# A change to a kernel

A Trainium2 kernel in raw Bass. Each change is traced through the code before it is run; then its result is given, and at the end why.

## The inputs

From the reference program:

~~~python
kernel_name = 'mk_recurrent_d2_jaxref_r8_12aa4e'
~~~

The reference program's inputs, by name, type and shape:

~~~text
L0_attn_x: float32 [1, 2048, 128]
L0_attn_Wq: float32 [128, 128]
L0_attn_bq: float32 [128]
L0_attn_Wk: float32 [128, 32]
L0_attn_bk: float32 [32]
L0_attn_Wv: float32 [128, 32]
L0_attn_bv: float32 [32]
L0_attn_ln_g: float32 [128]
L0_attn_ln_b: float32 [128]
L0_attn_Wo: float32 [128, 128]
L0_attn_bo: float32 [128]
L0_ffn_gate_W: float32 [128, 8]
L0_ffn_W1: float32 [8, 128, 64]
L0_ffn_b1: float32 [8, 64]
L0_ffn_W2: float32 [8, 64, 128]
L0_ffn_b2: float32 [8, 128]
L0_ffn_Ws1: float32 [128, 64]
L0_ffn_bs1: float32 [64]
L0_ffn_Ws2: float32 [64, 128]
L0_ffn_bs2: float32 [128]
L0_ffn_route_scale: float32 []
L1_attn_Wq: float32 [128, 128]
L1_attn_bq: float32 [128]
L1_attn_Wk: float32 [128, 128]
L1_attn_bk: float32 [128]
L1_attn_Wv: float32 [128, 128]
L1_attn_bv: float32 [128]
L1_attn_Wo: float32 [128, 128]
L1_attn_bo: float32 [128]
L1_ffn_router_w: float32 [64, 128]
L1_ffn_w_gate: float32 [64, 128, 96]
L1_ffn_w_up: float32 [64, 128, 96]
L1_ffn_w_down: float32 [64, 96, 128]
L1_ffn_ws_gate_up: float32 [128, 192]
L1_ffn_ws_down: float32 [96, 128]
~~~

## The kernel

This version passes the check below. Parts that the changes do not touch are left out, as marked.

~~~python
import numpy as np
import concourse.bass as bass
from concourse import mybir
from contextlib import ExitStack
FP32 = mybir.dt.float32
BF16 = mybir.dt.bfloat16
I32 = mybir.dt.int32
U32 = mybir.dt.uint32
ALU = mybir.AluOpType
ACT = mybir.ActivationFunctionType
AX = mybir.AxisListType
P = 128
T = 2048
D = 128
NT = T // P
CH = 512
NC = T // CH
TPC = CH // P
H = 16
HD = D // H
KV0 = 4
NG = 4
HPG = H // NG
VW = HD + 1
E0, F0 = 8, 64
E1, F1, TOPK, CAP = 64, 96, 8, 64
NJ = E1 // 2
JB = 4
ROUNDS = CAP // 8
EPT = P // 8
QPR = E1 // EPT
MP = NT // 2
UB = 4
NPW = 3
NU = H * NC * MP
V2 = VW * VW
LN_EPS = 1e-5
MASKED = -1e30
YAT_TOP = 1.1
YAT_A = 2.1 * 2.1
YAT_B = 2 * 2.1 - YAT_TOP
IN_SHAPES = {
# ... lines 43 to 50 left out
def two_layers(nc, ins, out, scratch, lin, slot_out):
    ctx = ExitStack()
    with ctx:
        def sb(name, shape, dt=FP32):
            return ctx.enter_context(nc.sbuf_tensor(name, shape, dt))
        def sem(name):
            return ctx.enter_context(nc.semaphore(name))
        bank = [ctx.enter_context(nc.psum_tensor(f"bank{i}", [P, CH], FP32)) for i in range(4)]
        pair_bank = [ctx.enter_context(nc.psum_tensor(f"pair_bank{i}", [P, 2, CH], FP32)) for i in range(2)]
        X = sb("X", [P, NT, D])
        XN = sb("XN", [P, NT, D])
        XNT = sb("XNT", [P, T])
        QFT = sb("QFT", [P, H // 2, T], BF16)
        KFT = sb("KFT", [P, H // 2, T], BF16)
        Q32 = sb("Q32", [P, NT, D])
        K32 = sb("K32", [P, NT, D])
        VA = sb("VA", [P, NT, H * VW + 32 - VW])
        WORK = sb("WORK", [P, 2, HPG * 2 * CH])
        SG = sb("SG", [P, NT, D])
        AO = Q32
# ... lines 71 to 84 left out
        OT = nrm[:, 0:2, :]
# ... lines 86 to 103 left out
        GC = sb("GC", [1, H * VW])
        work = WORK[:, :, :].rearrange("p a b -> p (a b)")
        workb = work.bitcast(BF16)
        QF = workb[:, 0:8192].rearrange("p (b t n) -> p b t n", b=2, t=TPC)
        KF = workb[:, 8192:16384].rearrange("p (b t n) -> p b t n", b=2, t=TPC)
        NM = E0 * F0 // P + 1
# ... lines 110 to 112 left out
        HT = lambda c, m: ht_slots[c % 2 * NM + m]
        MF = sb("MF", [P, TPC, 2, P], BF16)
        MX = sb("MX", [P, 2, HPG * TPC, NC])
# ... lines 116 to 119 left out
        xn = XN[:].rearrange("p t n -> p (t n)")
        split_rest = [XN[:, 0:2 * TPC, :], XNT[:, 0:2 * CH].rearrange("p (t n) -> p t n", n=D)]
        PW = work[:, 0:NPW * UB * CH].rearrange("p (b u n) -> p b u n", b=NPW, u=UB)
        NUM = work[:, NPW * UB * CH:].rearrange("p (t h n) -> p t h n", t=NT, h=H)
        DEN = nrm[:, 3, 0:NT * H].rearrange("p (t h) -> p t h", h=H)
        TS = nrm[0:V2, 0:2, :]
        a0, a1, a2 = np.cumsum([0, 2 * CH, 2 * TPC * V2]).tolist()
        UCOPY = XNT[:, a0:a1].rearrange("p (b n) -> p b n", b=2)
        TT = XNT[:, a1:a2].rearrange("p (b n) -> p b n", b=2)
        MM = xn[:, 0:2 * MP * V2].rearrange("p (b m n) -> p b m n", b=2, m=MP)
        MT = xn[:, 2 * MP * V2:3 * MP * V2].rearrange("p (m n) -> p m n", m=MP)
        LROW = iota[:, 0:H * V2].rearrange("p (h n) -> p h n", h=H)
        LG, RP, MK, EX = (work[:, T + i * NT * E1:T + (i + 1) * NT * E1].rearrange("p (t e) -> p t e", t=NT) for i in range(4))
        MX8 = sb("MX8", [P, NT, 8])
        SC = work[0:E1, NJ * (D + E1):NJ * (D + E1) + T]
        IOD = work[0:E1, 0:T]
        TK = sb("TK", [E1, CAP])
        TOK = sb("TOK", [P, NJ])
        IDX = sb("IDX", [P, NJ], I32)
        WS = sb("WS", [P, NJ])
        WT = sb("WT", [E1, CAP])
        AR = sb("AR", [E1, 2, EPT, 8])
# ... lines 142 to 146 left out
        CODE = early_qft[:, 0:NT * E1].rearrange("p (t e) -> p t e", e=E1)
        VALID = early_qft[:, NT * E1:2 * NT * E1].rearrange("p (t e) -> p t e", e=E1)
        MKB = early_qft[:, 2 * NT * E1:2 * NT * E1 + NT * E1 // 2].bitcast(BF16).rearrange("p (t e) -> p t e", e=E1)
        GPD = TOPK // 2
        GY = wgu0[:].rearrange("p (b k n) -> p b k n", b=3, k=GPD)
        WSEL = work[:, NJ * (D + E1):NJ * (D + E1) + ROUNDS * E1].rearrange("p (r q a) -> p r q a", r=ROUNDS, q=QPR)
        YW = XNT[:, 2 * CH:4 * CH].rearrange("p (b j n) -> p b j n", b=2, j=JB)
        SQ = work[:, NJ * (D + E1) + T // 2:NJ * (D + E1) + T // 2 + CH]
        GX = work[:, 0:NJ * (D + E1)].rearrange("p (j n) -> p j n", j=NJ)
        XBT = KFT[:, :, :].rearrange("p a b -> p (a b)").bitcast(FP32)[:, 0:NJ * P].rearrange("p (j n) -> p j n", j=NJ)
        HH = XN[:].rearrange("p t n -> p (t n)")[0:F1, :].rearrange("p (b n) -> p b n", b=4)
        SHH = SG[:].rearrange("p t n -> p (t n)")[0:F1, :]
        later_kft = KFT[:, :, :].rearrange("p a b -> p (a b)").bitcast(FP32)[:, NJ * P:2 * NJ * P]
        later_qft = QFT[:, :, :].rearrange("p a b -> p (a b)").bitcast(FP32)[:, H // 4 * T - 2 * 2 * JB * D:]
        NGU, NDN = 2 * 2 * JB * F1, 2 * JB * D
        wgu = [m.rearrange("p (w h j f) -> p w h j f", w=2, h=2, j=JB) for m in (
            wgu0[:], later_kft[:, 0:NGU], later_kft[:, NGU:2 * NGU])]
        wdn = [m[0:F1].rearrange("p (h j n) -> p h j n", h=2, j=JB) for m in (
            later_qft[:, 0:NDN], later_qft[:, NDN:2 * NDN], later_kft[:, 2 * NGU:2 * NGU + NDN])]
        def sems(*names):
            return {n: sem(n) for n in names}
        S = sems(
            "consts", "selectors", "dve_step", "pool_step", "out_stored",
            "moe_rows_out", "linear_out", "linear_in")
        weights_in = [sem(f"weights_in{c}") for c in range(3)]
        x_in = [sem(f"x_in{c}") for c in range(NC)]
        gu_in = [sem(f"gate_up_in{c}") for c in range(3)]
        dn_in = [sem(f"down_in{c}") for c in range(3)]
        y_stored = [sem(f"y_stored{c}") for c in range(2)]
        outputs_in = [sem(f"outputs_in{c}") for c in range(3)]
        gathered = [sem(f"gathered{c}") for c in range(ROUNDS)]
        L = [
# ... lines 179 to 184 left out
        F = sems("gates_psum", "sig_ready", "gates_ready", "gateT_psum", "gateT_ready", "h_psum", "h_act",
                 "gsel_psum", "h_gated", "ffn_silu")
        M = sems("max_scores", "max_done", "minus_max", "mT_psum", "m_rows_a", "m_rows_b")
        R = sems("logits_psum", "logits_evac", "shifted", "exp_ready", "route_ready", "maskT_psum", "score_ready",
# ... lines 189 to 191 left out
        Y = sems("distances", "copied", "product", "logs", "inverse", "sums", "sums_evac", "sumsT", "sumsT_evac",
# ... lines 193 to 200 left out
        NJB = NJ // JB
        WEIGHTS = [
# ... lines 203 to 216 left out
        STEPS = [(c, g) for c in range(NC) for g in range(NG)]
        def causal_units(c):
            full = [[(2 * m, 0, CH), (2 * m + 1, CH, CH)] for m in range(TPC * c // 2)]
            b = TPC * c
            return full + [[(b, 0, CH), (b + 1, CH, CH - P), (b + 3, 2 * CH - P, P)], [(b + 2, 0, CH - 2 * P)]]
        def yat_units(c):
            return [[(2 * m, 0, CH), (2 * m + 1, CH, CH)] for m in range(NT // 2)]
        UNITS = [causal_units, yat_units]
        KSTEPS = [[(n, k) for n, (c, g) in enumerate(STEPS) for k in range(len(UNITS[l](c)))] for l in range(2)]
        width_of = lambda unit: unit[-1][1] + unit[-1][2]
        N_KSTEPS = [len(k) for k in KSTEPS]
        def scores(l, ks):
            return HPG * ks
        MAXIMA = [[(hd, i, kc) for hd in range(HPG) for i in range(TPC) for kc in range(c + 1)] for c, g in STEPS]
        MAX_BASE = np.cumsum([0] + [len(m) for m in MAXIMA]).tolist()
        PIECES = (("logits", 0), ("logits", 1), ("values", 0), ("values", 1), ("logits", 2), ("values", 2),
                  ("logits", 3), ("values", 3))
        NPC = len(PIECES)
        KS_WIDTH = [width_of(UNITS[0](STEPS[n][0])[k]) for n, k in KSTEPS[0]]
        PIECE_WIDTH = [KS_WIDTH[ks] if what == "logits" else KS_WIDTH[max(ks - 1, 0)]
                       for ks in range(len(KSTEPS[0])) for what, _ in PIECES]
        FIRST_KS = [ks for ks, (n, k) in enumerate(KSTEPS[0]) if k == 0] + [len(KSTEPS[0])]
        def maxima_plan():
            plan, done, first = [], MAX_BASE[1], 0
            for n in range(len(STEPS) - 1):
                end = NPC * (FIRST_KS[n + 1] - 1) + 2
                total, at = sum(PIECE_WIDTH[first:end]), 0
                for piece in range(first, end):
                    at += PIECE_WIDTH[piece]
                    plan.append(MAX_BASE[n + 1] + len(MAXIMA[n + 1]) * at // total)
                first = end
            return plan + [MAX_BASE[-1]] * (NPC * len(KSTEPS[0]) - len(plan))
        MAX_PLAN = maxima_plan()
        MAX_OF = [(n, i) for n, m in enumerate(MAXIMA) for i in range(len(m))]
        SPLIT_AFTER = (3, 5)
        REFINE_AFTER, SCALE_AFTER, RANKS_AFTER, SHARED_AFTER, LINEAR_AFTER = 0, 1, 1, (4, 5), 6
        hidden_step = lambda c, m: NM * c + m + max(0, c - 1)
        down_step = lambda c: NM * min(c + 2, NC) + c
        H_STEPS = down_step(NC - 1) + 1
        ACT_KEYS = (1, 2)
# ... lines 257 to 272 left out
            def store_outputs(b):
                sp.wait_ge(R["y_weighted"], b + 1)
                for h in range(2):
                    sp.dma_start(slot_out_rows[:, h * NJ + b * JB:h * NJ + (b + 1) * JB, :],
                                 YW[h * CAP:(h + 1) * CAP, b % 2]).then_inc(y_stored[b % 2], 16)
# ... lines 278 to 303 left out
        def _(pool):
            n_pool = [0]
            def step(ins_):
                n_pool[0] += 1
                ins_.then_inc(S["pool_step"], 1)
                pool.wait_ge(S["pool_step"], n_pool[0])
# ... lines 310 to 422 left out
            def pair_matrices(h):
                if h >= 1:
                    pool.wait_ge(Y["matrices"], h)
                if h >= 2:
                    pool.wait_ge(Y["sums"], NC * MP * (h - 1))
                V3 = VA[:, :, h * VW:(h + 1) * VW].rearrange("p (m b) j -> p m b j", b=2)
                K3 = K32[:, :, h * HD:(h + 1) * HD].rearrange("p (m b) i -> p m b i", b=2)
# ... lines 430 to 435 left out
                step(last)
                pool.tensor_tensor(MM[:, h % 2], MM[:, h % 2], MT, ALU.add).then_inc(Y["matrices"], 1)
            def combine(i):
                h, c = divmod(i, NC)
# ... lines 440 to 450 left out
                pool.tensor_tensor(NUM[:, ts, h, :], t_[:, :, 0, 0:HD], t_[:, :, HD, 0:HD], ALU.add)
                pool.tensor_tensor(DEN[:, ts, h], t_[:, :, 0, HD], t_[:, :, HD, HD], ALU.add).then_inc(Y["combined"], 1)
            def gather_outputs(i):
                t, half = divmod(i, 2)
                for k in range(GPD):
                    pool.indirect_dma_start(
                        out=GY[:, i % 3, k, :], out_offset=None, in_=slot_out[:, :],
                        in_offset=bass.IndirectOffsetOnAxis(ap=slot_rows[:, t, half * GPD + k:half * GPD + k + 1].bitcast(U32), axis=0),
                    ).then_inc(outputs_in[i % 3], 16)
            def add_outputs(i):
                t = i // 2
                pool.wait_ge(outputs_in[i % 3], 16 * GPD * (i // 3 + 1))
                step(pool.tensor_tensor(GY[:, i % 3, 0:2], GY[:, i % 3, 0:2], GY[:, i % 3, 2:4], ALU.add))
                step(pool.tensor_tensor(GY[:, i % 3, 0], GY[:, i % 3, 0], GY[:, i % 3, 1], ALU.add))
                step(pool.tensor_tensor(SG[:, t, :], SG[:, t, :], GY[:, i % 3, 0], ALU.add))
# ... lines 466 to 483 left out
        def _(act):
            def norm(l):
                act.wait_ge(L[l]["var_ready"], 1)
                act.activation(nrm[:, 1, 0:NT], nrm[:, 0, 0:NT], ACT.Sqrt).then_inc(L[l]["std_ready"], 1)
                for c in range(NC):
                    act.wait_ge(L[l]["xnT_psum"], c + 1)
                    act.copy(XNT[:, c * CH:(c + 1) * CH], bank[c % 2][:]).then_inc(L[l]["xnT_ready"], 1)
            def evacuate_qkv(l, scale, nk, tiles, src_of):
                for t in tiles:
                    src = src_of(t)
                    act.wait_ge(L[l]["proj_psum"], t + 1)
                    act.activation(Q32[:, t, :], src[:, 0:D], ACT.Copy, scale=scale)
                    act.copy(K32[:, t, 0:nk * HD], src[:, D:D + nk * HD])
                    act.copy(VA[:, t, 0:nk * VW].rearrange("p (h n) -> p h n", n=VW)[:, :, 0:HD],
                             src[:, D + nk * HD:D + 2 * nk * HD].rearrange("p (h n) -> p h n", n=HD)).then_inc(L[l]["qkv_evac"], 1)
            def evacuate_features(l, c):
                for t in range(c * TPC, (c + 1) * TPC):
                    act.wait_ge(L[l]["featT_psum"], t + 1)
                    src = pair_bank[t % 2][:, 0, :].bitcast(BF16).rearrange("p (a n) -> p a n", n=P)
                    last = act.copy(QFT[:, :, t * P:(t + 1) * P], src)
                    if l == 1 and c in ACT_KEYS:
                        last = act.copy(KFT[:, :, t * P:(t + 1) * P],
                                        pair_bank[t % 2][:, 1, :].bitcast(BF16).rearrange("p (a n) -> p a n", n=P))
                    last.then_inc(L[l]["qfeat_evac"], 1)
            def duplicates(c):
                act.wait_ge(L[1]["staged"], c + 1)
                q = QF[:, c % 2].rearrange("p t (h n) -> p (t h) n", n=64)
                act.copy(q[:, :, 16:24], q[:, :, 8:16])
                act.copy(q[:, :, 32:40], q[:, :, 8:16]).then_inc(N1["dup_queries"], 1)
            norm(0)
            act.wait_ge(F["gates_psum"], 1)
# ... lines 515 to 518 left out
            for c in range(NC):
                act.wait_ge(F["gateT_psum"], c + 1)
                act.copy(gateT[0:E0, c * CH:(c + 1) * CH], bank[c % 2][0:E0, :]).then_inc(F["gateT_ready"], 1)
            def ffn_out(c):
                i = down_step(c)
                act.wait_ge(F["h_psum"], i + 1)
                act.copy(SG[:, c * TPC:(c + 1) * TPC, :], bank[i % 2][:].rearrange("p (t n) -> p t n", n=D)).then_inc(F["h_act"], 1)
            for c in range(NC + 1):
                for m in range(NM if c < NC else 0):
# ... lines 528 to 532 left out
                if c >= 1:
                    ffn_out(c - 1)
                    evacuate_features(0, c - 1)
            act.preload_act_table_set("natural_log_exp_and_others")
            def m_rows(n):
                c, g = STEPS[n]
                act.wait_ge(M["mT_psum"], n + 1)
                src = bank[3][:, :].bitcast(BF16).rearrange("p (a n) -> p a n", n=CH)
                act.copy(QFT[0:2, 2 * g:2 * g + 2, c * CH:(c + 1) * CH], src[0:2]).then_inc(M["m_rows_a"], 1)
            m_rows(0)
            for ks, (n, k) in enumerate(KSTEPS[0]):
                c, g = STEPS[n]
                w = width_of(UNITS[0](c)[k])
                for hd in range(HPG):
                    if hd == 3 and k == len(UNITS[0](c)) - 1 and n + 1 < len(STEPS):
                        m_rows(n + 1)
                    u = HPG * ks + hd
                    act.wait_ge(L[0]["scores"], u + 1)
                    if ks >= 2 and hd == 0:
                        act.wait_ge(L[0]["sums"], ks - 1)
                    act.activation(WORK[:, ks % 2, hd * 2 * CH:hd * 2 * CH + w],
                                   pair_bank[u % 2][:].rearrange("p a b -> p (a b)")[:, 0:w],
                                   ACT.Exp).then_inc(L[0]["probs"], 1)
            def end_layer(l):
                for c in range(NC):
                    act.wait_ge(L[l]["lnT_psum"], c + 1)
                    if l == 0:
                        act.activation(XNT[:, c * CH:(c + 1) * CH], bank[c % 2][:], ACT.Identity, bias=ln_b[:],
                                       scale=ln_g[:]).then_inc(L[l]["lnT_ready"], 1)
                    else:
                        act.copy(XNT[:, c * CH:(c + 1) * CH], bank[c % 2][:]).then_inc(L[l]["lnT_ready"], 1)
            act.wait_ge(L[0]["ao_ready"], len(STEPS) + 1)
            act.activation(nrm[:, 1, 0:NT], nrm[:, 0, 0:NT], ACT.Sqrt).then_inc(L[0]["std_ready"], 1)
            act.activation(SG[:], SG[:], ACT.Silu).then_inc(F["ffn_silu"], 1)
            end_layer(0)
            norm(1)
            for b in range(2):
                act.wait_ge(R["logits_psum"], b + 1)
                act.copy(LG[:, 8 * b:8 * b + 8, :], bank[b][:].rearrange("p (t e) -> p t e", e=E1)).then_inc(R["logits_evac"], 1)
            pair_side = lambda t: pair_bank[t % 2][:, 0, :]
            evacuate_qkv(1, 1.0, H, range(0, 8), pair_side)
# ... lines 574 to 576 left out
            def shared_silu(c):
                act.wait_ge(R["sh_psum"], c + 1)
                if c >= 2:
                    act.wait_ge(R["sh_ready"], c - 1)
                act.activation(HH[:, c % 2, :], pair_bank[c % 2][0:F1, 0, :], ACT.Silu).then_inc(R["sh_silu"], 1)
# ... lines 582 to 584 left out
            for b in range(NJB):
                act.wait_ge(R["xbT_psum"], b + 1)
                act.copy(XBT[:, b * JB:(b + 1) * JB, :].rearrange("p j n -> p (j n)"), bank[2 + b % 2][:]).then_inc(R["xbT_ready"], 1)
            shared_silu(2)
            shared_silu(3)
            act.wait_ge(N1["qk_sq"], 1)
            act.activation(nrm[:, 1, :], nrm[:, 0, :], ACT.Sqrt).then_inc(N1["qk_norm"], 1)
            for b in range(NJB):
# ... lines 593 to 598 left out
                if b >= 2:
                    act.wait_ge(R["y_psum"], b - 1)
                act.copy(HH[:, 2 + b % 2, :], pair_bank[b % 2][0:F1, 1, :]).then_inc(R["silu_ready"], 1)
                if b == SPLIT_AFTER[0] + 2:
                    duplicates(0)
                if b in SHARED_AFTER:
                    for c in range(2 * SHARED_AFTER.index(b), 2 * SHARED_AFTER.index(b) + 2):
                        act.wait_ge(R["shared_psum"], c + 1)
                        act.copy(SG[:, c * TPC:(c + 1) * TPC, :], bank[c % 2][:].rearrange("p (t n) -> p t n", n=D)).then_inc(R["shared_evac"], 1)
            duplicates(1)
            for c in range(NC):
# ... lines 610 to 613 left out
            def evacuate_pair_sums(i):
                act.wait_ge(Y["sums"], MP * (i + 1))
                if i >= 2:
                    act.wait_ge(Y["sumsT"], i - 1)
                act.copy(TS[:, i % 2, :], bank[i % 2][0:V2, :]).then_inc(Y["sums_evac"], 1)
            def evacuate_transposed(i):
                act.wait_ge(Y["sumsT"], i + 1)
                if i >= 2:
                    act.wait_ge(Y["combined"], i - 1)
                act.copy(TT[:, i % 2, :], bank[2 + i % 2][:, 0:TPC * V2]).then_inc(Y["sumsT_evac"], 1)
            NB = NU // UB
            BPI = MP // UB
# ... lines 626 to 643 left out
        def _(dve):
            n_dve = [0]
            def step(ins_):
                n_dve[0] += 1
                ins_.then_inc(S["dve_step"], 1)
                dve.wait_ge(S["dve_step"], n_dve[0])
            def inverse_std(l, ready_sem, ready_value, first):
                n = NT
                dve.wait_ge(ready_sem, ready_value)
                refine(n, 0.0)
            def refine(n, add):
                v, s, r, y = (nrm[:, i, 0:n] for i in range(4))
                step(dve.tensor_scalar(s, s, 1e-30, None, ALU.max))
                step(dve.reciprocal(r, s))
                step(dve.tensor_tensor(y, v, r, ALU.mult))
                step(dve.tensor_tensor(y, y, s, ALU.add))
                step(dve.tensor_scalar(y, y, 0.5, add, ALU.mult, ALU.add))
                step(dve.reciprocal(y, y))
            def stats(src, l, c):
                for t in range(c * TPC, (c + 1) * TPC):
                    last = dve.bn_stats(st[:, t, :], src[:, t, :])
                step(last)
                for t in range(c * TPC, (c + 1) * TPC):
                    last = dve.bn_aggr(mv[:, t, :], st[:, t, :])
                step(last)
            def layernorm(l, src, dst, var_sem, std_wait, done_sem):
                step(dve.tensor_scalar(nrm[:, 0, 0:NT], mv[:, :, 1], LN_EPS, None, ALU.add))
                dve.sem_inc(var_sem, 1)
                dve.wait_ge(L[l]["std_ready"], std_wait)
                refine(NT, 0.0)
                for t in range(NT):
                    last = dve.tensor_scalar(dst[:, t, :], src[:, t, :], mv[:, t, 0:1], nrm[:, 3, t:t + 1],
                                             ALU.subtract, ALU.mult)
                    if t % TPC == TPC - 1:
                        last.then_inc(done_sem, 1)
# ... lines 679 to 700 left out
            def evacuate_kfeatures(l, nk, c):
                for t in range(c * TPC, (c + 1) * TPC):
                    dve.wait_ge(L[l]["featT_psum"], t + 1)
                    src = pair_bank[t % 2][:, 1, :].bitcast(BF16)[:, 0:nk * 64].rearrange("p (a n) -> p a n", n=P)
                    if l == 0:
                        dve.tensor_copy(KFT[0:64, 0:nk:2, t * P:(t + 1) * P], src[0:64])
                        dve.tensor_copy(KFT[64:128, 1:nk:2, t * P:(t + 1) * P], src[64:128]).then_inc(L[l]["kfeat_evac"], 1)
                    else:
                        dve.tensor_copy(KFT[:, 0:nk // 2, t * P:(t + 1) * P], src).then_inc(L[l]["kfeat_evac"], 1)
# ... lines 710 to 728 left out
            dve.tensor_tensor(gatew[:], small[:, :, 16:24],
                              nrm[:, 1, 0:NT].unsqueeze(2).to_broadcast([P, NT, E0]), ALU.mult).then_inc(F["gates_ready"], 1)
            dve.wait_ge(L[0]["qkv_evac"], NT)
            for c in range(NC):
                for m in range(NM - 1):
                    i = (NM - 1) * c + m
                    dve.wait_ge(F["h_act"], hidden_step(c, m) + 1)
                    dve.wait_ge(F["gsel_psum"], i + 1)
                    dve.tensor_tensor(HT(c, m), HT(c, m), bank[2 + i % 2][:], ALU.mult).then_inc(F["h_gated"], 1)
                split_features(0, KV0, c)
                if c >= 1:
                    evacuate_kfeatures(0, KV0, c - 1)
            evacuate_kfeatures(0, KV0, NC - 1)
            def maxima(lo, hi):
                for u in range(lo, hi):
                    n, i = MAX_OF[u]
                    hd, qt, kc = MAXIMA[n][i]
                    c, g = STEPS[n]
                    w = CH if kc < c else (qt + 1) * P
                    dve.wait_ge(M["max_scores"], u + 1)
                    dve.reduce_max(MX[:, n % 2, hd * TPC + qt, kc:kc + 1], bank[u % 2][:, 0:w], AX.X).then_inc(M["max_done"], 1)
            def minus_max(n):
                c, g = STEPS[n]
                dve.wait_ge(M["max_done"], MAX_BASE[n + 1])
                m32 = small[:, 0, 0:16]
                m3 = m32.rearrange("p (a b) -> p a b", a=HPG)
                step(dve.tensor_reduce(m32, MX[:, n % 2, :, 0:c + 1], axis=AX.X, op=ALU.max))
                step(dve.tensor_scalar(m32, m32, -1.0, None, ALU.mult))
                if n >= 1:
                    dve.wait_ge(M["mT_psum"], n)
                hi = MF[:].rearrange("p t a (e n) -> p (a e) t n", n=64)
                step(dve.tensor_copy(hi[:, :, :, 0], m3))
                dve.tensor_tensor(hi[:, :, :, 1], m3, hi[:, :, :, 0], ALU.subtract).then_inc(M["minus_max"], 1)
            def max_rows(n):
                c, g = STEPS[n]
                dve.wait_ge(M["mT_psum"], n + 1)
                src = bank[3][:, :].bitcast(BF16).rearrange("p (a n) -> p a n", n=CH)
                dve.tensor_copy(QFT[64:66, 2 * g:2 * g + 2, c * CH:(c + 1) * CH], src[64:66]).then_inc(M["m_rows_b"], 1)
            def evacuate_sums(l, n):
                dve.wait_ge(L[l]["sums"], sum(1 for m, _ in KSTEPS[l] if m <= n))
                if n >= 2:
                    dve.wait_ge(L[l]["sumsT"], n - 1)
                dve.tensor_copy(OT[:, n % 2, :], bank[2][:]).then_inc(L[l]["sums_evac"], 1)
            def normalize(l, n):
                c, g = STEPS[n]
                dve.wait_ge(L[l]["sumsT"], n + 1)
                src = bank[3][:].rearrange("p (t h n) -> p t h n", t=TPC, n=32)
                den = small[:, 1, 0:16].rearrange("p (t h) -> p t h", t=TPC)
                if l == 0:
                    step(dve.reciprocal(den, src[:, :, :, HD]))
                else:
                    step(dve.tensor_scalar(den, src[:, :, :, HD], 1e-6, None, ALU.add))
                    step(dve.reciprocal(den, den))
                dst = AO[:, c * TPC:(c + 1) * TPC, g * 32:(g + 1) * 32].rearrange("p t (h n) -> p t h n", n=HD)
                dve.tensor_tensor(dst, src[:, :, :, 0:HD], den.unsqueeze(3).to_broadcast([P, TPC, HPG, HD]),
                                  ALU.mult).then_inc(L[l]["ao_ready"], 1)
            maxima(0, MAX_BASE[1])
            minus_max(0)
            max_rows(0)
            for n in range(len(STEPS) + 1):
                first = NPC * FIRST_KS[n]
                done = MAX_PLAN[first - 1] if n >= 1 else MAX_BASE[1]
                if n < len(STEPS):
                    maxima(done, MAX_PLAN[first + NPC - 2])
                if n >= 1:
                    evacuate_sums(0, n - 1)
                if n < len(STEPS):
                    maxima(MAX_PLAN[first + NPC - 2], MAX_PLAN[first + NPC])
                if n >= 1:
                    normalize(0, n - 1)
                if n == len(STEPS) - 1:
                    dve.wait_ge(L[0]["ao_ready"], n)
                    for c in range(NC - 1):
                        stats(AO, 0, c)
                if n + 1 < len(STEPS):
                    last = NPC * (FIRST_KS[n + 1] - 1)
                    maxima(MAX_PLAN[first + NPC], MAX_BASE[n + 2])
# ... lines 806 to 809 left out
            def add_branches(l):
                for c in range(NC):
                    ts = slice(c * TPC, (c + 1) * TPC)
                    dve.wait_ge(L[l]["y_psum"], c + 1)
                    dve.tensor_tensor(AO[:, ts, :], bank[2 + c % 2][:].rearrange("p (t n) -> p t n", n=D), SG[:, ts, :],
                                      ALU.mult).then_inc(L[l]["y_used"], 1)
                    dve.wait_ge(L[l]["y_used"], c + 1)
                    dve.tensor_tensor(X[:, ts, :], X[:, ts, :], AO[:, ts, :], ALU.add).then_inc(L[l]["x_done"], 1)
                    if l == 0:
                        dve.wait_ge(L[0]["x_done"], c + 1)
                        stats(X, 1, c)
            dve.wait_ge(L[0]["ao_ready"], len(STEPS))
            stats(AO, 0, NC - 1)
            layernorm(0, AO, AO, L[0]["ao_ready"], 2, L[0]["ao_ready"])
# ... lines 824 to 828 left out
            def squares():
                dve.wait_ge(L[1]["qkv_evac"], NT)
                for i, src in enumerate(flat):
                    for c in range(NC):
                        at = i * n1 + c * TPC * H
                        step(dve.tensor_tensor(SQ, src[:, c * CH:(c + 1) * CH], src[:, c * CH:(c + 1) * CH], ALU.mult))
                        step(dve.tensor_reduce(nrm[:, 0, at:at + TPC * H], SQ.rearrange("p (a n) -> p a n", n=HD), axis=AX.X, op=ALU.add))
                dve.sem_inc(N1["qk_sq"], 1)
            def scale_queries_keys():
                for i, (src, sign) in enumerate(zip(flat, (1.0, -1.0))):
                    s3 = src.rearrange("p (a n) -> p a n", n=HD)
                    dve.scalar_tensor_tensor(s3, s3, sign, nrm[:, 3, i * n1:(i + 1) * n1].unsqueeze(2).to_broadcast([P, n1, HD]),
                                             ALU.mult, ALU.mult).then_inc(N1["qk_scaled"], 1)
                dve.wait_ge(N1["qk_scaled"], 2)
            def find_slot_rows():
                for half in range(2):
                    ts = slice(half * NT // 2, (half + 1) * NT // 2)
                    rank = bank[half][:].rearrange("p (t e) -> p t e", e=E1)
                    dve.wait_ge(R["rank_psum"], half + 1)
                    dve.scalar_tensor_tensor(VALID[:, ts], rank, CAP + 0.5, MKB[:, ts], ALU.is_le, ALU.mult)
                    step(dve.tensor_tensor(CODE[:, ts], rank, expert_base[:].unsqueeze(1).to_broadcast([P, NT // 2, E1]), ALU.add))
                    step(dve.tensor_tensor(CODE[:, ts], CODE[:, ts], VALID[:, ts], ALU.mult))
                for t in range(NT):
                    last = dve.max(MX8[:, t, :], CODE[:, t, :])
                step(last)
                dve.tensor_copy(slot_rows[:], MX8[:]).then_inc(R["rows_ready"], 1)
# ... lines 855 to 860 left out
            step(last)
            dve.tensor_tensor(EX, LG, MX8[:, :, 0:1].to_broadcast([P, NT, E1]), ALU.subtract).then_inc(R["shifted"], 1)
            step(dve.tensor_tensor(MK, LG, RP, ALU.not_equal))
            dve.wait_ge(R["exp_ready"], 1)
            step(dve.tensor_tensor(EX, EX, MK, ALU.mult))
            step(dve.tensor_reduce(nrm[:, 0, 0:NT], EX, axis=AX.X, op=ALU.add))
            step(dve.reciprocal(nrm[:, 1, 0:NT], nrm[:, 0, 0:NT]))
            dve.tensor_tensor(EX, EX, nrm[:, 1, 0:NT].unsqueeze(2).to_broadcast([P, NT, E1]), ALU.mult).then_inc(R["route_ready"], 1)
            dve.wait_ge(S["selectors"], 1)
            step(dve.tensor_scalar(IOD, iota[0:E1, :], -1.0, float(T), ALU.mult, ALU.add))
# ... lines 871 to 875 left out
            def round_indices(r):
                dve.wait_ge(R["slotT_psum"], r + 1)
                cols = slice(r * QPR, (r + 1) * QPR)
                step(dve.tensor_scalar(TOK[:, cols], bank[r % 2][:, 0:QPR], -1.0, float(T), ALU.mult, ALU.add))
                dve.tensor_scalar(IDX[:, cols], TOK[:, cols], float(T - 1), None, ALU.min).then_inc(R["idx_ready"], 1)
            for r in range(ROUNDS):
                step(dve.max(TK[:, 8 * r:8 * r + 8], SC))
                dve.tensor_tensor(AR[:, r % 2], TK[:, 8 * r:8 * r + 8].unsqueeze(1).to_broadcast([E1, EPT, 8]), expert_row[:],
                                  ALU.mult).then_inc(R["slots_ready"], 1)
                if r < ROUNDS - 1:
                    step(dve.match_replace(SC, TK[:, 8 * r:8 * r + 8], SC, 0.0))
# ... lines 887 to 889 left out
            for c in range(NC):
# ... lines 891 to 893 left out
                dve.tensor_tensor(SHH[:, c * CH:(c + 1) * CH], pair_bank[c % 2][0:F1, 1, :],
                                  HH[:, c % 2, :], ALU.mult).then_inc(R["sh_ready"], 1)
            for r in range(ROUNDS):
                dve.wait_ge(gathered[r], 16 * QPR)
# ... lines 898 to 906 left out
            for b in range(NJB):
# ... lines 908 to 910 left out
                dve.tensor_tensor(YW[:, b % 2], bank[2 + b % 2][:].rearrange("p (j n) -> p j n", n=D),
                                  WS[:, b * JB:(b + 1) * JB].unsqueeze(2).to_broadcast([P, JB, D]), ALU.mult).then_inc(R["y_weighted"], 1)
                if b == REFINE_AFTER:
                    dve.wait_ge(N1["qk_norm"], 1)
# ... lines 915 to 922 left out
            dve.tensor_copy(G32[:], bank[0][:, 0:H * VW])
            dve.tensor_scalar(GC[:], bank[1][0:1, 0:H * VW], -YAT_B, None, ALU.mult).then_inc(N1["g_ready"], 1)
            for c in range(NC):
                if c not in ACT_KEYS:
                    evacuate_kfeatures(1, H, c)
                if c + 2 < NC:
                    split_features(1, H, c + 2)
            for u in range(NU):
                dve.wait_ge(Y["distances"], u + 1)
                if u % UB == 0 and u // UB >= NPW:
                    dve.wait_ge(Y["sums"], UB * (u // UB - NPW + 1))
                dve.tensor_copy(UCOPY[:, u % 2, :], pair_bank[u % 2][:, 1, :]).then_inc(Y["copied"], 1)
                dve.wait_ge(Y["copied"], u + 1)
                dve.tensor_tensor(PW[:, (u // UB) % NPW, u % UB, :], pair_bank[u % 2][:, 0, :], UCOPY[:, u % 2, :],
                                  ALU.mult).then_inc(Y["product"], 1)
            dve.wait_ge(Y["combined"], NU // MP)
            step(dve.tensor_scalar(DEN, DEN, 1e-6, None, ALU.add))
            step(dve.reciprocal(DEN, DEN))
            dve.tensor_tensor(AO[:].rearrange("p t (h n) -> p t h n", n=HD), NUM,
                              DEN.unsqueeze(3).to_broadcast([P, NT, H, HD]), ALU.mult).then_inc(L[1]["ao_ready"], 1)
            dve.wait_ge(R["z_silu"], 1)
            add_branches(1)
        @block.tensor
        def _(pe):
            def transpose_tiles(src, c, dst):
                for i in range(TPC):
                    last = pe.transpose(dst[:, i * P:(i + 1) * P], src[:, c * TPC + i, :], ident[:])
                return last
            def norm(l):
                for c in range(NC):
                    pe.wait_ge(L[l]["xn_ready"], c + 1)
                    if c >= 2:
                        pe.wait_ge(L[l]["xnT_ready"], c - 1)
                    transpose_tiles(XN, c, bank[c % 2]).then_inc(L[l]["xnT_psum"], 1)
            def project(l, w, b, n):
                pe.wait_ge(L[l]["xnT_ready"], NC)
                for t in range(NT):
                    if t >= 2:
                        pe.wait_ge(L[l]["qkv_evac"], t - 1)
                    o = bank[t % 2] if l == 0 else pair_bank[t % 2][:, 0, :]
                    pe.matmul(o[:, 0:n], XNT[:, t * P:(t + 1) * P], w[:], start=True, stop=False)
                    pe.matmul(o[:, 0:n], first_row[:], b[:], start=False, stop=True).then_inc(L[l]["proj_psum"], 1)
            def features(l, nk, chunk):
                for t in range(chunk * TPC, (chunk + 1) * TPC):
# ... lines 967 to 998 left out
            def hidden(c):
                for m in range(NM):
# ... lines 1001 to 1004 left out
                    w = w1[:, m * P:(m + 1) * P] if m < NM - 1 else ws1[:]
                    pe.matmul(bank[i % 2][0:rows, :], w, XNT[:, c * CH:(c + 1) * CH], start=True, stop=True).then_inc(F["h_psum"], 1)
                    if m < NM - 1:
                        j = (NM - 1) * c + m
                        if j >= 2:
                            pe.wait_ge(F["h_gated"], j - 1)
                        pe.matmul(bank[2 + j % 2][:], gsel[:, m, :], gateT[:, c * CH:(c + 1) * CH], start=True, stop=True).then_inc(F["gsel_psum"], 1)
            def down(c):
                pe.wait_ge(F["h_gated"], (NM - 1) * (c + 1))
# ... lines 1014 to 1057 left out
            def unit_sums(ks, quarter):
# ... lines 1059 to 1062 left out
                if quarter == 0:
                    pe.wait_ge(L[0]["probs"], HPG * (ks + 1))
                    if k == 0 and n >= 1:
                        pe.wait_ge(L[0]["sums_evac"], n)
                last_quarter = 3 if len(unit) > 1 else 1
                for blk, at, w in blocks:
# ... lines 1069 to 1074 left out
                if quarter == last_quarter:
                    last.then_inc(L[0]["sums"], 1)
            def sums_transpose(l, n):
                pe.wait_ge(L[l]["sums_evac"], n + 1)
                if n >= 1:
                    pe.wait_ge(L[l]["ao_ready"], n)
                if l == 0:
                    k = min(n + 2, len(STEPS))
                    pe.wait_ge(M["m_rows_a"], k)
                    pe.wait_ge(M["m_rows_b"], k)
                for i in range(TPC):
                    last = pe.transpose(bank[3][:, i * P:(i + 1) * P], OT[:, n % 2, i * P:(i + 1) * P], ident[:])
                last.then_inc(L[l]["sumsT"], 1)
            def max_scores(lo, hi):
                for u in range(lo, hi):
# ... lines 1090 to 1101 left out
            def max_transpose(n):
                pe.wait_ge(M["minus_max"], n + 1)
                if n >= 2:
                    pe.wait_ge(L[0]["ao_ready"], n - 1)
                dst = bank[3][:].bitcast(BF16).rearrange("p (a n) -> p a n", n=CH)
                for a in range(2):
                    for i in range(TPC):
                        last = pe.transpose(dst[:, a, i * P:(i + 1) * P], MF[:, i, a, :], identb[:])
                last.then_inc(M["mT_psum"], 1)
# ... lines 1111 to 1128 left out
                        max_transpose(n + 1)
            for quarter in range(2):
                unit_sums(len(KSTEPS[0]) - 1, quarter)
            sums_transpose(0, nsteps - 1)
            def end_layer(l, w, b):
                for c in range(NC):
                    if l == 0:
                        pe.wait_ge(L[0]["ao_ready"], nsteps + 1 + c + 1)
                    else:
                        pe.wait_ge(L[1]["ao_ready"], 1)
                    if c >= 2:
                        pe.wait_ge(L[l]["lnT_ready"], c - 1)
                    transpose_tiles(AO, c, bank[c % 2]).then_inc(L[l]["lnT_psum"], 1)
                for t in range(NT):
                    c, i = divmod(t, TPC)
                    if i == 0:
                        pe.wait_ge(L[l]["lnT_ready"], c + 1)
                        if c >= 2:
                            pe.wait_ge(L[l]["y_used"], c - 1)
                    o = bank[2 + c % 2][:, i * D:(i + 1) * D]
                    pe.matmul(o, XNT[:, t * P:(t + 1) * P], w[:], start=True, stop=False)
                    last = pe.matmul(o, first_row[:], b[:], start=False, stop=True)
                    if i == TPC - 1:
                        last.then_inc(L[l]["y_psum"], 1)
            pe.wait_ge(weights_in[2], 16 * len(WEIGHTS[2]))
            end_layer(0, wo[0], bo[0])
            norm(1)
            pe.wait_ge(L[1]["xnT_ready"], NC)
            for t in range(NT):
                last = pe.matmul(bank[t // 8][:, (t % 8) * E1:(t % 8 + 1) * E1], XNT[:, t * P:(t + 1) * P], router[:], start=True, stop=True)
# ... lines 1159 to 1169 left out
            def shared(c):
                if c < 2:
                    pe.wait_ge(L[1]["qkv_evac"], NT)
                else:
                    pe.wait_ge(R["sh_ready"], c - 1)
                for which in range(2):
                    last = pe.matmul(pair_bank[c % 2][0:F1, which, :], wsgu[:, which * F1:(which + 1) * F1],
                                     XNT[:, c * CH:(c + 1) * CH], start=True, stop=True)
                last.then_inc(R["sh_psum"], 1)
# ... lines 1179 to 1181 left out
            for r in range(ROUNDS + 2):
                if r < ROUNDS:
# ... lines 1184 to 1187 left out
                    pe.matmul(bank[r % 2][:, 0:QPR], AR[:, r % 2].rearrange("p a s -> p (a s)"), expert_tile[:],
                              start=True, stop=True).then_inc(R["slotT_psum"], 1)
                b = r - 2
                if b >= 0:
# ... lines 1192 to 1208 left out
            def ranks():
                pe.wait_ge(R["ws_ready"], 1)
                pe.wait_ge(R["mask_copied"], 1)
                for half in range(2):
                    first, end = half * NT // 2, (half + 1) * NT // 2
                    pe.matmul(bank[half][:], upto[:], MKB[:, first:end].rearrange("p t e -> p (t e)"), start=True, stop=False)
                    for t in range(end - 1):
                        at = max(t + 1, first)
                        last = pe.matmul(bank[half][:, (at - first) * E1:], all_ones[:],
                                         MKB[:, t:t + 1].to_broadcast([P, end - at, E1]), start=False, stop=t == end - 2)
                    last.then_inc(R["rank_psum"], 1)
            def shared_out(c):
                pe.wait_ge(R["rows_ready"], 1)
                if c >= 2:
                    pe.wait_ge(R["shared_evac"], c - 1)
                for i in range(TPC):
                    t = c * TPC + i
                    last = pe.matmul(bank[c % 2][:, i * D:(i + 1) * D], SHH[:, t * P:(t + 1) * P], wsd[:], start=True, stop=True)
                last.then_inc(R["shared_psum"], 1)
            def linear_part():
                pe.wait_ge(N1["qk_scaled"], 2)
                pe.wait_ge(R["shared_evac"], NC)
                for t in range(NT):
                    pe.matmul(bank[0][:, 0:H * VW], K32[:, t, :], VA[:, t, 0:H * VW], start=t == 0, stop=t == NT - 1)
                for t in range(NT):
                    last = pe.matmul(bank[1][0:1, 0:H * VW], ones_col[:], VA[:, t, 0:H * VW], start=t == 0, stop=t == NT - 1)
                last.then_inc(N1["g_psum"], 1)
            xbt5 = XBT.rearrange("p (r q) (a s) -> p r q a s", r=ROUNDS, a=EPT)
            expert_rows = lambda e: xbt5[:, :, e // EPT, e % EPT, :]
            def gate_up(b):
                pe.wait_ge(R["xbT_ready"], NJB)
                pe.wait_ge(gu_in[b % len(wgu)], 64 * (b // len(wgu) + 1))
                if b >= 2:
                    pe.wait_ge(R["silu_ready"], b - 1)
                for which in range(2):
                    for i in range(JB):
                        for half in range(2):
                            last = pe.matmul(pair_bank[b % 2][0:F1, which, i * P + half * CAP:i * P + (half + 1) * CAP],
                                             wgu[b % len(wgu)][:, which, half, i, :],
                                             expert_rows(half * NJ + b * JB + i), start=True, stop=True)
                last.then_inc(R["gu_psum"], 1)
            def expert_down(b):
                pe.wait_ge(R["h_ready"], b + 1)
                pe.wait_ge(dn_in[b % len(wdn)], 32 * (b // len(wdn) + 1))
                if b >= 2:
                    pe.wait_ge(R["y_weighted"], b - 1)
                for i in range(JB):
                    for half in range(2):
                        last = pe.matmul(bank[2 + b % 2][64 * half:64 * half + 64, i * D:(i + 1) * D],
                                         HH[:, 2 + b % 2, i * P + half * CAP:i * P + (half + 1) * CAP],
                                         wdn[b % len(wdn)][:, half, i, :], start=True, stop=True)
                last.then_inc(R["y_psum"], 1)
# ... lines 1261 to 1277 left out
            def distances(u):
                i, m = divmod(u, MP)
                h, c = divmod(i, NC)
                r = 64 * (h % 2)
                if u >= 2:
                    pe.wait_ge(Y["product"], u - 1)
                for b in range(2):
                    blk = 2 * m + b
                    last = pe.matmul(pair_bank[u % 2][:, b, :], KFT[r:r + 64, h // 2, blk * P:(blk + 1) * P],
                                     QFT[r:r + 64, h // 2, c * CH:(c + 1) * CH], start=True, stop=True)
                last.then_inc(Y["distances"], 1)
            def pair_sums(u):
                i, m = divmod(u, MP)
                h, c = divmod(i, NC)
                if u % UB == 0:
                    pe.wait_ge(Y["inverse"], u // UB + 1)
                if m == 0:
                    pe.wait_ge(Y["matrices"], h + 1)
                    if i >= 2:
                        pe.wait_ge(Y["sums_evac"], i - 1)
                last = pe.matmul(bank[i % 2][0:V2, :], MM[:, h % 2, m, :], PW[:, (u // UB) % NPW, u % UB, :],
                                 start=m == 0, stop=m == MP - 1)
                last.then_inc(Y["sums"], 1)
            def pair_sums_transpose(i):
                pe.wait_ge(Y["sums_evac"], i + 1)
                if i >= 2:
                    pe.wait_ge(Y["sumsT_evac"], i - 1)
                for q in range(TPC):
                    last = pe.transpose(bank[2 + i % 2][:, q * V2:(q + 1) * V2], TS[:, i % 2, q * P:(q + 1) * P], ident[0:V2, 0:V2])
                last.then_inc(Y["sumsT"], 1)
            LAG = 2 * UB
# ... lines 1309 to 1317 left out
def kernel(**inputs):
# ... lines 1319 to 1345 left out
    for name, shape in IN_SHAPES.items():
        arrays[f"in_{name}"] = np.ascontiguousarray(laid[name])
        assert arrays[f"in_{name}"].shape == shape, name
        ins[name] = nc.dram_tensor(f"in_{name}", shape, FP32, kind="ExternalInput").ap()
    out = nc.dram_tensor("out", (T, D), FP32, kind="ExternalOutput").ap()
    scratch = nc.dram_tensor("token_rows", (T, D + E1), FP32, kind="Internal").ap()
    lin = nc.dram_tensor("linear_part", (H, V2), FP32, kind="Internal").ap()
    slot_out = nc.dram_tensor("slot_outputs", (1 + E1 * CAP, D), FP32, kind="Internal").ap()
# ... lines 1354 to 1357 left out
~~~

## The check

Each version is built for the chip and then run in the instruction-level simulator with its race detector on. The run must end, and the outputs must be finite and agree with the reference within bounds. A version can fail by a data race, a semaphore race, a deadlock, NaN or inf, wrong values, a read of memory that it has not written, or a refusal by the build. The simulator fills memory that was never written with NaN and refuses most reads of bytes that still belong to an earlier tile.

## Change 1, to the kernel above

~~~diff
--- before.py
+++ after.py
@@ -163,6 +163,7 @@
             wgu0[:], later_kft[:, 0:NGU], later_kft[:, NGU:2 * NGU])]
         wdn = [m[0:F1].rearrange("p (h j n) -> p h j n", h=2, j=JB) for m in (
             later_qft[:, 0:NDN], later_qft[:, NDN:2 * NDN], later_kft[:, 2 * NGU:2 * NGU + NDN])]
+        AOT = [XNT[:], xn]
         def sems(*names):
             return {n: sem(n) for n in names}
         S = sems(
@@ -539,6 +540,11 @@
                 act.wait_ge(M["mT_psum"], n + 1)
                 src = bank[3][:, :].bitcast(BF16).rearrange("p (a n) -> p a n", n=CH)
                 act.copy(QFT[0:2, 2 * g:2 * g + 2, c * CH:(c + 1) * CH], src[0:2]).then_inc(M["m_rows_a"], 1)
+            def evacuate_sums(n):
+                act.wait_ge(L[0]["sums"], FIRST_KS[n + 1])
+                if n >= 2:
+                    act.wait_ge(L[0]["sumsT"], n - 1)
+                act.copy(OT[:, n % 2, :], bank[2][:]).then_inc(L[0]["sums_evac"], 1)
             m_rows(0)
             for ks, (n, k) in enumerate(KSTEPS[0]):
                 c, g = STEPS[n]
@@ -553,6 +559,9 @@
                     act.activation(WORK[:, ks % 2, hd * 2 * CH:hd * 2 * CH + w],
                                    pair_bank[u % 2][:].rearrange("p a b -> p (a b)")[:, 0:w],
                                    ACT.Exp).then_inc(L[0]["probs"], 1)
+                if k == 0 and n >= 1:
+                    evacuate_sums(n - 1)
+            evacuate_sums(len(STEPS) - 1)
             def end_layer(l):
                 for c in range(NC):
                     act.wait_ge(L[l]["lnT_psum"], c + 1)
@@ -560,7 +569,7 @@
                         act.activation(XNT[:, c * CH:(c + 1) * CH], bank[c % 2][:], ACT.Identity, bias=ln_b[:],
                                        scale=ln_g[:]).then_inc(L[l]["lnT_ready"], 1)
                     else:
-                        act.copy(XNT[:, c * CH:(c + 1) * CH], bank[c % 2][:]).then_inc(L[l]["lnT_ready"], 1)
+                        act.copy(AOT[1][:, c * CH:(c + 1) * CH], bank[c % 2][:]).then_inc(L[l]["lnT_ready"], 1)
             act.wait_ge(L[0]["ao_ready"], len(STEPS) + 1)
             act.activation(nrm[:, 1, 0:NT], nrm[:, 0, 0:NT], ACT.Sqrt).then_inc(L[0]["std_ready"], 1)
             act.activation(SG[:], SG[:], ACT.Silu).then_inc(F["ffn_silu"], 1)
@@ -764,11 +773,6 @@
                 dve.wait_ge(M["mT_psum"], n + 1)
                 src = bank[3][:, :].bitcast(BF16).rearrange("p (a n) -> p a n", n=CH)
                 dve.tensor_copy(QFT[64:66, 2 * g:2 * g + 2, c * CH:(c + 1) * CH], src[64:66]).then_inc(M["m_rows_b"], 1)
-            def evacuate_sums(l, n):
-                dve.wait_ge(L[l]["sums"], sum(1 for m, _ in KSTEPS[l] if m <= n))
-                if n >= 2:
-                    dve.wait_ge(L[l]["sumsT"], n - 1)
-                dve.tensor_copy(OT[:, n % 2, :], bank[2][:]).then_inc(L[l]["sums_evac"], 1)
             def normalize(l, n):
                 c, g = STEPS[n]
                 dve.wait_ge(L[l]["sumsT"], n + 1)
@@ -789,11 +793,7 @@
                 first = NPC * FIRST_KS[n]
                 done = MAX_PLAN[first - 1] if n >= 1 else MAX_BASE[1]
                 if n < len(STEPS):
-                    maxima(done, MAX_PLAN[first + NPC - 2])
-                if n >= 1:
-                    evacuate_sums(0, n - 1)
-                if n < len(STEPS):
-                    maxima(MAX_PLAN[first + NPC - 2], MAX_PLAN[first + NPC])
+                    maxima(done, MAX_PLAN[first + NPC])
                 if n >= 1:
                     normalize(0, n - 1)
                 if n == len(STEPS) - 1:
@@ -935,11 +935,13 @@
                 dve.wait_ge(Y["copied"], u + 1)
                 dve.tensor_tensor(PW[:, (u // UB) % NPW, u % UB, :], pair_bank[u % 2][:, 0, :], UCOPY[:, u % 2, :],
                                   ALU.mult).then_inc(Y["product"], 1)
-            dve.wait_ge(Y["combined"], NU // MP)
-            step(dve.tensor_scalar(DEN, DEN, 1e-6, None, ALU.add))
-            step(dve.reciprocal(DEN, DEN))
-            dve.tensor_tensor(AO[:].rearrange("p t (h n) -> p t h n", n=HD), NUM,
-                              DEN.unsqueeze(3).to_broadcast([P, NT, H, HD]), ALU.mult).then_inc(L[1]["ao_ready"], 1)
+            for c in range(NC):
+                ts = slice(c * TPC, (c + 1) * TPC)
+                dve.wait_ge(Y["combined"], NU // MP - NC + c + 1)
+                step(dve.tensor_scalar(DEN[:, ts], DEN[:, ts], 1e-6, None, ALU.add))
+                step(dve.reciprocal(DEN[:, ts], DEN[:, ts]))
+                dve.tensor_tensor(AO[:, ts, :].rearrange("p t (h n) -> p t h n", n=HD), NUM[:, ts],
+                                  DEN[:, ts].unsqueeze(3).to_broadcast([P, TPC, H, HD]), ALU.mult).then_inc(L[1]["ao_ready"], 1)
             dve.wait_ge(R["z_silu"], 1)
             add_branches(1)
         @block.tensor
@@ -1135,7 +1137,7 @@
                     if l == 0:
                         pe.wait_ge(L[0]["ao_ready"], nsteps + 1 + c + 1)
                     else:
-                        pe.wait_ge(L[1]["ao_ready"], 1)
+                        pe.wait_ge(L[1]["ao_ready"], c + 1)
                     if c >= 2:
                         pe.wait_ge(L[l]["lnT_ready"], c - 1)
                     transpose_tiles(AO, c, bank[c % 2]).then_inc(L[l]["lnT_psum"], 1)
@@ -1146,7 +1148,7 @@
                         if c >= 2:
                             pe.wait_ge(L[l]["y_used"], c - 1)
                     o = bank[2 + c % 2][:, i * D:(i + 1) * D]
-                    pe.matmul(o, XNT[:, t * P:(t + 1) * P], w[:], start=True, stop=False)
+                    pe.matmul(o, AOT[l][:, t * P:(t + 1) * P], w[:], start=True, stop=False)
                     last = pe.matmul(o, first_row[:], b[:], start=False, stop=True)
                     if i == TPC - 1:
                         last.then_inc(L[l]["y_psum"], 1)
~~~

### Trace

1. The diff, in order.
- `AOT = [XNT[:], xn]`: two views, no new space.
- ACT gains `evacuate_sums(n)`: reads `bank[2]`, writes `OT[:, n % 2]` (`nrm` rows 0 and 1), waits on `sums` and `sumsT`, increments `sums_evac`. It is called after the `k == 0` exponentials of step n, and once after the loop.
- ACT `end_layer(1)` writes `xn` instead of `XNT`.
- DVE loses its `evacuate_sums`; two `maxima` ranges become one.
- The final DVE division runs per chunk on `DEN`, `NUM`, `AO`, with `ao_ready` reaching 4.
- PE waits for `ao_ready` c + 1 and reads `AOT[l]` as the stationary operand.

2. Threshold of the moved evacuation. The old value was the number of key steps with m <= n; the new one is `FIRST_KS[n + 1]`. Steps 0 to 3 have c = 0 with two units each, so `FIRST_KS` begins 0, 2, 4, 6, 8. For n = 0 both give 2. For n = 15 the appended `len(KSTEPS[0])` is read, again the full count. The values agree.

3. Does ACT block on sums that PE can only produce after a later ACT instruction? For n = 1, ks = 2, ACT does four exponentials (u = 8 to 11), then waits `sums` >= 2. Sum 2 belongs to ks = 1, whose `unit_sums` waits `probs` >= `HPG * (ks + 1)` = 8, already given by u = 0 to 7. By `PIECES` and `PIECE_WIDTH`, the values of ks - 1 interleave with the logits of ks, so quarter 3 follows logits 3 of ks = 2, whose bank is freed by exponentials ahead of the evacuation. PE's next use of `bank[2]` waits `sums_evac` >= 1 in quarter 0 of ks = 2, which waits for nothing later on ACT. After the loop, `evacuate_sums(15)` waits for the final sum, which PE issues in its two trailing quarters; the last unit has one block, so `last_quarter` is 1. No cycle.

4. Can `m_rows(n + 1)` on ACT meet a loop through the new place? It runs at hd == 3 of the last k and needs `max_transpose(n + 1)`, hence `minus_max(n + 1)`, hence DVE past `normalize(n - 1)`, hence `sumsT` n and `sums_evac` n. ACT gives that at k = 0 of step n. Every c has at least two units, so the last k is at least 1 and the evacuation comes first. In the other direction, `sums_transpose(n - 1)` waits `m_rows_a` >= n + 1, which `m_rows(n)` supplied in step n - 1. For n = 15 the min caps it at 16, and 16 are issued. The placement loop of PE is left out in part, but its order is unchanged and ACT's new instruction is not behind anything later. Closed.

5. The DVE loop. `maxima(done, MAX_PLAN[first + NPC])` joins two contiguous ranges, so each maximum is still taken once and in order. `normalize` stays after the same upper bound; removing the evacuation only drops a block. The dropped DVE wait on `sums` is covered by `normalize`'s wait on `sumsT`, which PE produces after `sums_evac`, itself after `sums`.

6. Is `nrm` now written across engines without order? `OT` slot n % 2 is rewritten by ACT only after `sumsT` >= n - 1: for n = 2, transpose 0 has read slot 0. Earlier DVE use of `nrm[:, 1, 0:NT]` for `gatew` precedes the DVE `minus_max` that feeds `mT_psum`, which ACT awaited in `m_rows(0)`. Later, `layernorm(0)` writes `nrm[:, 0]` after `normalize(15)`, which waited `sumsT` 16; ACT's Sqrt into `nrm[:, 1]` follows `ao_ready` 17. Both slots are free. PE cannot be writing `bank[2]` during the ACT read, since it awaits `sums_evac`; the bank collision that the Trainium skill's PSUM page describes does not arise. An ACT copy from PSUM to fp32 SBUF is legal.

7. Division by chunks. `NU // MP` is 64. Waits are 61, 62, 63, 64. `combine(i)` with i = 60 is h = 15, c = 0, so at 61 every head's chunk 0 has been combined. The definition of `ts` inside `combine` is left out; `divmod(i, NC)` and the TT width of TPC tiles fit token chunk c. While Pool runs i = 61 to 63 it writes tiles 4 to 15 of `NUM` and `DEN`; DVE touches tiles 0 to 3. `DEN[:, ts]` is [128, 4, 16], its broadcast [128, 4, 16, 8], matching `NUM[:, ts]` and the rearranged `AO` chunk. The two in-place steps are each waited for. Chunk 3 runs at 64, so all `NUM` is covered.

8. Banks 0 and 1 at the early transposes. Could PE write chunk 0 to `bank[0]` while ACT still evacuates pair sum 62? In the base, `ao_ready` 1 depended on all 64 combinations, so a PE `end_layer(1)` ahead of any remaining pair transpose would have hung. It therefore follows `pair_sums_transpose(63)`, which waited `sums_evac` >= 64. Both banks have been read. `bank[2]` and `bank[3]` are written only by the later matmuls, after PE has awaited `ao_ready` 4, which implies every `combine` and thus every `evacuate_transposed`.

9. `xn` as destination. ACT's c = 0 copy covers columns 0 to 511, inside `MM` slot 0; slot 1 is columns 648 to 1295, `MT` 1296 to 1943. `MM` is read by PE `pair_sums` before the transposes, and the Trainium skill's tensor engine page says MATMULs start and complete in program order, so `lnT_psum` 1 follows them. Pool's last `MM` and `MT` accesses precede `matrices` 16, awaited by PE for h = 15. Other `XN` tenants, such as `HH` and the layer-0 split buffer, belong to phases ahead of the pair loop. Had `XNT` stayed the destination, chunk 2 would have met `TT` at columns 1024 to 1671 while Pool might still read it; `xn` avoids this.

10. Reads of `AOT`. Layer 0 writes and reads `XNT`; layer 1 writes and reads `xn`, both [128, 2048] fp32. PE waits `lnT_ready` c + 1 for each chunk, and the four copies fill columns 0 to 2047. `add_branches(1)` rewrites `AO` only after `y_psum`, which follows all transposes on PE. `lnT_ready` c - 1 still protects banks 0 and 1 for c = 2, 3. `ao_ready` of layer 1 has only DVE increments, so each threshold has one meaning.

11. Weighing. No fault was found on the printed lines. The riskiest access is ACT's write of `xn` over `MM` and `MT`, closed by `act.wait_ge(L[l]["lnT_psum"], c + 1)` behind PE's in-order `pair_sums`; next is the moved evacuation, closed by its `sums` and `sumsT` waits. The left-out parts of `combine` and the PE placement loop leave a small doubt. The forecast is a pass.

Verdict before the run: it passes the check (chance of passing: 93 in 100).

### Result

The version passed the check.

## Why change 1 passed

A near version failed with a data race:

~~~text
RaceCondition: Single-core race (core 0)
WRITE(XNT) without proper synchronization with prior op READ(XNT) which is Pool instruction #901, but this WRITE is only synchronized with Pool instructions through #898.
Prior Instruction I-2093 :  PL TensorTensor wait:S[pool_step]>=459 out=[dt.float32@XNT_set+1348:[[2048, 128], [81, 4], [1, 36]]] in=[dt.float32@XNT_set+1348:[[2048, 128], [81, 4], [1, 36]], dt.float32@XNT_set+1384:[[2048, 128], [81, 4], [1, 36]]] op=AluOpType.add  update:S[pool_step]++1
Current Instruction I-4183 : ACT TensorCopy wait:S[l1_lnT_psum]>=3 out=[dt.float32@XNT_set+1024:[[2048, 128], [1, 512]]] in=[dt.float32@bank0_set:[[512, 128], [1, 512]]]  update:S[l1_lnT_ready]++1
~~~

From that version to this one:

~~~diff
--- before.py
+++ after.py
@@ -164,4 +164,5 @@
         wdn = [m[0:F1].rearrange("p (h j n) -> p h j n", h=2, j=JB) for m in (
             later_qft[:, 0:NDN], later_qft[:, NDN:2 * NDN], later_kft[:, 2 * NGU:2 * NGU + NDN])]
+        AOT = [XNT[:], xn]
         def sems(*names):
             return {n: sem(n) for n in names}
@@ -569,5 +570,5 @@
                                        scale=ln_g[:]).then_inc(L[l]["lnT_ready"], 1)
                     else:
-                        act.copy(XNT[:, c * CH:(c + 1) * CH], bank[c % 2][:]).then_inc(L[l]["lnT_ready"], 1)
+                        act.copy(AOT[1][:, c * CH:(c + 1) * CH], bank[c % 2][:]).then_inc(L[l]["lnT_ready"], 1)
             act.wait_ge(L[0]["ao_ready"], len(STEPS) + 1)
             act.activation(nrm[:, 1, 0:NT], nrm[:, 0, 0:NT], ACT.Sqrt).then_inc(L[0]["std_ready"], 1)
@@ -1148,5 +1149,5 @@
                             pe.wait_ge(L[l]["y_used"], c - 1)
                     o = bank[2 + c % 2][:, i * D:(i + 1) * D]
-                    pe.matmul(o, XNT[:, t * P:(t + 1) * P], w[:], start=True, stop=False)
+                    pe.matmul(o, AOT[l][:, t * P:(t + 1) * P], w[:], start=True, stop=False)
                     last = pe.matmul(o, first_row[:], b[:], start=False, stop=True)
                     if i == TPC - 1:
~~~

The weakest place is the early start of the last layer. `dve.wait_ge(Y["combined"], NU // MP - NC + c + 1)` releases chunk 2 at 63, when `combine(63)` may still be running on Pool. PE then transposes chunk 2, and ACT evacuates it on `lnT_psum` 3.

In the near version ACT wrote `XNT[:, c * CH:(c + 1) * CH]`, columns 1024 to 1535. `TT` fills columns 1024 to 1671 of that buffer. Slot 1, used by `combine(63)`, starts at 1024 + 324 = 1348, exactly the `XNT_set+1348` of Pool instruction I-2093. ACT's I-4183 was ordered with Pool only through #898, while the read is #901. The message names this pair.

Here `AOT = [XNT[:], xn]` sends ACT's copy and PE's layer-1 stationary read to `xn`. Its tenants in the pair loop, `MM` and `MT`, are finished: the last Pool accesses precede `Y["matrices"]` 16, and PE's `pair_sums` reads precede the transposes behind `lnT_psum`, since the Trainium skill's tensor engine page has MATMULs start and complete in program order. In the original kernel one division after `combined` 64 protected `XNT`. The deciding rule, from message and code: a buffer overwritten by another engine than its last reader's needs a wait covering that reader.

On a chip. No chip run of this version is shown, and a pass in the simulator leaves that open.

The trace in hindsight. The pass was reached by the right cause. Step 9 decided it: it placed `TT` at columns 1024 to 1671, named chunk 2 and said that `xn` avoids the clash, which the near version's message confirms.

Step 3 is false where it ties sum 2 to "quarter 3 follows logits 3 of ks = 2": the unit of ks = 1 has one block, so `last_quarter` is 1 and sum 2 fires at quarter 1, after logits 1. Its finding of no cycle stands.

Steps 3 and 4 rested partly on PE's left-out loop, step 7 on the left-out `ts` of `combine`, and step 8 on the PE order inferred from a hang in the base (not run). The pass settles these doubts for the simulator only.

To carry over. When one wait on all of a producer's work is split into per-chunk waits, check each buffer that later stages overwrite against the producer's scratch still in use for the remaining chunks, by column range and slot.
